# A change to a kernel

A Trainium2 kernel in raw Bass. Each change is traced through the code before it is run; then its result is given, and at the end why.

## The inputs

The reference program's inputs, by name, type and shape:

~~~text
x: float32 [4, 512, 512]
ctx_512: float32 [4, 512, 128]
L0_xattn_W0: float32 [8, 128, 64]
L0_xattn_a_self0: float32 [8, 64]
L0_xattn_a_neigh0: float32 [8, 64]
L0_xattn_b0: float32 [8, 64]
L0_xattn_W1: float32 [8, 512, 64]
L0_xattn_a_self1: float32 [8, 64]
L0_xattn_a_neigh1: float32 [8, 64]
L0_xattn_b1: float32 [8, 64]
L0_ffn_gate_w: float32 [16, 512]
L0_ffn_expert_up_w: float32 [16, 704, 512]
L0_ffn_expert_down_w: float32 [16, 512, 352]
L0_ffn_shared_up_w: float32 [1408, 512]
L0_ffn_shared_down_w: float32 [512, 704]
~~~

## The kernel

This version passes the check below. Parts that the changes do not touch are left out, as marked.

~~~python
import concourse.bass as bass
from concourse import mybir
from contextlib import ExitStack
def gat_then_experts(nc, x, ctxT, W0, as0, an0, b0, W1, as1, an1, b1, gateT, experts, out):
    f32 = mybir.dt.float32
    ALU = mybir.AluOpType
    ACT = mybir.ActivationFunctionType
    AX = mybir.AxisListType
    i32 = mybir.dt.int32
    f32r = mybir.dt.float32r
    G, N, D = x.shape
    P = 128
    NC = N // P
    H, F_IN, O = W0.shape
    KC = D // P
    TT = G * NC
    R = H * NC
# ... lines 18 to 21 left out
    HP = H // 2
    AHEAD_X = 6
    AHEAD_E = 4
    FREE = 2
    T = G * N
    E = gateT.shape[1]
# ... lines 28 to 31 left out
    WL = experts.shape[2]
    DC = 3
    I = (WL - DC * D) // (2 * KC)
    LASTD = I - (DC - 1) * P
    SS = SH * TT
    RS = T * TOPK // P + E - 1
    PADS = P
    UP = KC * 2 * I
# ... lines 40 to 43 left out
    with ctx:
        def sb(name, shape, dt=f32):
            return ctx.enter_context(nc.sbuf_tensor(name, shape, dt))
# ... lines 47 to 51 left out
        ctx_sb = sb("ctx_sb", [P, N])
        w0_sb = sb("w0_sb", [P, 1, H, O])
        with nc.sbuf_tensor("attention", [P, 4 * WL], f32) as attention:
            pass
        split = ctx.enter_context(nc.sbuf_tensor("split", [P, 4 * WL], f32r))
        w_stage = sb("w_stage", [P, 2 * WL])
        at = [0]
        def shared_space(cols):
            at[0] += cols
            return attention[:, at[0] - cols:at[0]]
        w1_sb = shared_space(KC * H * O).rearrange("p (k h o) -> p k h o", k=KC, h=H)
        att_bc = sb("att_bc", [P, 4, H * O])
        b_col = sb("b_col", [P, 2, HP])
        b_neg = sb("b_neg", [P, 2, HP])
        prod = sb("prod", [P, H * O])
        wa = sb("wa", [P, 1 + KC, 2 * H])
        ident = sb("ident", [P, P])
        stats = sb("stats", [P, TT, 6])
# ... lines 70 to 80 stand in the diff
        mx = sb("mx", [P, RING])
        rsum = sb("rsum", [P, RING])
        rec = sb("rec", [P, RING])
# ... lines 84 to 90 stand in the diff
        count_p = sb("count_p", [P, E])
        below = sb("below", [P, E, E])
        token = sb("token", [P, TT])
# ... lines 94 to 99 stand in the diff
        score = sb("score", [P, TT, E])
        rmax = sb("rmax", [P, TT])
        rtot = sb("rtot", [P, TT])
        gtop = sb("gtop", [P, TT, NGR])
        grank = sb("grank", [P, TT, NGR])
        gcmp = sb("gcmp", [P, TT, NGR])
        rank = sb("rank", [P, TT, E])
        cmp = sb("cmp", [P, TT, E])
        sel = sb("sel", [P, TT, E])
# ... lines 109 to 113 left out
        first = sb("first", [P, E])
# ... lines 115 to 144 left out
        sum_sb = ctx_sb
        y_sb = t_sb
        zrow = sb("zrow", [PADS, D])
        xn_rows = nc.dram_tensor("xn_rows", [T + PADS, D], f32, kind="Internal").ap()
        BEFORE_COUNTS = TT // 2 - 1 - TT // 4
        tr_ps = pb("tr_ps", [P, 2, NC, P])
        o_ps = pb("o_ps", [P, 2, N])
        f_ps = pb("f_ps", [P, NC, H * O])
        def hidden_ps(a, b):
            return f_ps[:, 0, a * P:b * P].rearrange("p (c q) -> p c q", q=P)
        w_in = sem("w_in")
        x_in = [sem(f"x_in{g}") for g in range(G)]
        ctx_in = sem("ctx_in")
        t_out = sem("t_out")
        t_in = [sem(f"t_in{i}") for i in range(2)]
# ... lines 160 to 166 left out
        st_done = sem("st_done")
        st_copied = sem("st_copied")
        s_turned = sem("s_turned")
        s_copied = sem("s_copied")
        feat_done = sem("feat_done")
        feat_copied = sem("feat_copied")
        scol_ready = sem("scol_ready")
        head_feat_ready = sem("head_feat_ready")
        x_ready = sem("x_ready")
        z_ready = sem("z_ready")
        e_ready = sem("e_ready")
# ... lines 178 to 185 left out
        hT_ready = sem("hT_ready")
        h_turned = sem("h_turned")
        x2_ready = sem("x2_ready")
# ... lines 189 to 227 left out
        sp_waited, pool_waited, dve_waited, pe_waited = [sem(f"{n}_waited") for n in ("sp", "pool", "dve", "pe")]
        block = ctx.enter_context(nc.Block())
        @block.sync
        def _(sp):
            sp.dma_start(w0_sb[:, 0, :, :], W0.rearrange("h f o -> f h o")).then_inc(w_in, 16)
            for n, a in enumerate((as0, an0, as1, an1)):
                sp.dma_start(att_bc[:, n, :], a.rearrange("h o -> (h o)").partition_broadcast(P)).then_inc(w_in, 16)
            for k in range(KC):
                sp.dma_start(w1_sb[:, k, :, :], W1[:, k * P:(k + 1) * P, :].rearrange("h f o -> f h o")).then_inc(w_in, 16)
            for n, a in enumerate((b0, b1)):
                sp.dma_start(b_col[:, n, :], a.rearrange("(j i) o -> (i o) j", i=2),
                             allow_slow_non_contiguous=True).then_inc(w_in, 16)
            for g in range(G):
                sp.dma_start(x_sb[:, NC * g:NC * (g + 1), :], x_v[:, NC * g:NC * (g + 1), :]).then_inc(x_in[g], 16)
            for u in range(SH):
# ... lines 243 to 262 stand in the diff
            sp.dma_start(out[T:T + PADS, :], zrow[:]).then_inc(pads_out, 16)
            with sp.Fori(0, TT // 2) as j:
                for i in range(2):
                    sp.wait_ge(xn_ready, 2 * j + i + 1)
                    sp.dma_start(xn_rows[bass.ds((2 * j + i) * P, P), :], xg[:, i, :]).then_inc(xn_out[i], 16)
            for i in range(2):
                sp.wait_ge(xn_out[i], 16 * (TT // 2 + 1))
            sp.wait_ge(turned, TT + FREE)
            def load_tile(t, i):
                sp.dma_start(xg[:, i, :], xn_rows[bass.ds(t * P, P), :]).then_inc(tile_in[i], 16)
            def load_expert(e, i, n):
                sp.wait_ge(raw_in, 16 * n)
                sp.sem_inc(sp_waited, 1)
                sp.wait_ge(lo_ready, NP_ * (n - 1))
                sp.dma_start(w_stage[:, i * WL:(i + 1) * WL],
                             experts[bass.ds(e, 1), :, :].rearrange("a p w -> p (a w)")).then_inc(raw_in, 16)
# ... lines 279 to 282 left out
            def store_tile(t, i):
                sp.wait_ge(y_ready, t + 1)
                sp.dma_start(out[bass.ds(t * P, P), :], y_sb[:, i, :]).then_inc(tile_out[i], 16)
            with sp.Fori(0, TT // 2 - 1) as j:
                for i in range(2):
                    sp.wait_ge(turned, TT + 2 * j + i + 1 + FREE)
# ... lines 289 to 292 left out
            with sp.Fori(1, E // 2) as j:
                for i in range(2):
                    load_expert(2 * j + i, i, SH + 2 * j + i)
        @block.gpsimd
        def _(pool):
            nc.gpsimd.memset(ident[:], 0.0).then_inc(setup_pool, 1)
            pool.wait_ge(setup_pool, 1)
            nc.gpsimd.affine_select(out=ident[:], in_=ident[:], compare_op=ALU.not_equal, fill=1.0,
# ... lines 301 to 307 stand in the diff
            nc.gpsimd.memset(zrow[:], 0.0).then_inc(moe_consts, 1)
            pool.wait_ge(moe_set, 2)
            nc.gpsimd.affine_select(out=tri[:], in_=ones[:], compare_op=ALU.is_gt, fill=0.0, base=0,
                                    pattern=[[1, P]], channel_multiplier=-1).then_inc(moe_consts, 1)
            nc.gpsimd.affine_select(out=below[:], in_=below[:], compare_op=ALU.is_gt, fill=0.0, base=0,
                                    pattern=[[1, E], [-1, E]], channel_multiplier=0).then_inc(moe_consts, 1)
            exact = dict(allow_small_or_imprecise_dtypes=True)
            nc.gpsimd.iota(count[:], pattern=[[1, P]], base=0, channel_multiplier=0, **exact).then_inc(moe_consts, 1)
# ... lines 316 to 318 left out
            for i in range(2):
                pool.sem_inc(tile_out[i], 16)
            pool.sem_inc(turned, FREE)
            for i in range(2):
                pool.sem_inc(xn_out[i], 16)
            def sum_step(L, j, s):
                h, c = 2 * j + s // NC, s % NC
                i, slot = (s // NC) % 2, s % RING
                if c == 0:
                    pool.wait_ge(t_in[i], 16 * (HP * L + j + s // RING + 1))
                    pool.wait_ge(scol_ready, H * L + h + 1)
                pool.wait_ge(T_done, R * L + RING * j + s + 1)
                pool.sem_inc(pool_waited, 1)
                nc.gpsimd.tensor_scalar(ring[:, slot, :], t_sb[:, i, :], scol[:, i, c:c + 1], 1.0,
                                        ALU.add, ALU.mult).then_inc(x_ready, 1)
            def head_pair(L, j, last):
                for s in range(RING):
                    if not (last and s + AHEAD_X >= RING):
                        sum_step(L, j, s + AHEAD_X)
                    if s % 2 == 0:
                        pool.wait_ge(rec_ready, R // 2 * L + HP * j + s // 2 + 1)
                        pool.sem_inc(pool_waited, 1)
                    nc.gpsimd.tensor_scalar(ring[:, s, :], ring[:, s, :], rec[:, s:s + 1], 1.0,
                                            ALU.mult, ALU.mult).then_inc(alpha_ready, 1)
            with pool.Fori(0, G) as g:
                for l in range(2):
# ... lines 345 to 347 left out
                    with pool.Fori(0, HP - 1) as j:
                        head_pair(L, j, False)
                    head_pair(L, HP - 1, True)
            pool.wait_ge(x2_ready, G * HP)
# ... lines 352 to 368 left out
            def shared_add(t, i, nth):
                pool.wait_ge(sum_copied, t + 1)
                pool.wait_ge(tile_out[i], 16 * nth + 16)
                pool.sem_inc(pool_waited, 1)
                nc.gpsimd.tensor_tensor(y_sb[:, i, :], sum_sb[:], x_sb[:, bass.ds(t, 1), :].rearrange("p a d -> p (a d)"),
                                        ALU.add).then_inc(y_ready, 1)
            def shared_tile(t, i, nth, first=False):
                shared_gate(2 * t)
                shared_hidden_low(2 * t)
                if not first:
# ... lines 379 to 382 left out
            def gather(r, i, copies):
                pool.wait_ge(turned, 2 * TT + r - 1 + FREE)
                nc.gpsimd.tensor_copy(gidx[:, i:i + 1], idx_tab[:, bass.ds(r, 1)]).then_inc(idx_copied, 1)
                pool.wait_ge(idx_copied, copies)
                pool.sem_inc(pool_waited, 1)
                nc.gpsimd.indirect_dma_start(xg[:, i, :], None, xn_rows, bass.IndirectOffsetOnAxis(ap=gidx[:, i:i + 1], axis=0),
                                             bounds_check=T + PADS - 1, oob_is_err=True).then_inc(xg_in[i], 16)
            def scatter(r, i, copies, first=False):
                nc.gpsimd.tensor_copy(sidx[:, i:i + 1], idx_tab[:, bass.ds(r, 1)]).then_inc(idx_copied, 1)
                if not first:
# ... lines 393 to 395 left out
                pool.sem_inc(pool_waited, 1)
                nc.gpsimd.indirect_dma_start(out, bass.IndirectOffsetOnAxis(ap=sidx[:, i:i + 1], axis=0), y_sb[:, i, :], None,
                                             bounds_check=T + PADS - 1, oob_is_err=True, compute_op=ALU.add).then_inc(added, 16)
            shared_x_low(0, 0)
            shared_tile(0, 0, 0, first=True)
            with pool.Fori(0, TT // 2 - 1) as j:
# ... lines 402 to 416 left out
            scatter(0, 0, 5, first=True)
            gather(4, 0, 6)
            scatter(1, 1, 7)
            with pool.Fori(1, (RS - 5) // 2) as j:
# ... lines 421 to 430 left out
        def _(act):
# ... lines 432 to 434 left out
            def exp_step(L, r, slot):
                act.wait_ge(e_ready, R * L + r + 1)
                nc.scalar.activation(ring[:, slot, :], ring[:, slot, :], ACT.Exp, bias=mx[:, slot:slot + 1], scale=-1.0,
                                     accum_out=rsum[:, slot:slot + 1]).then_inc(p_ready, 1)
            def elu_parts_step(L, l, j, i):
                half = slice(O * i, O * i + O)
                act.wait_ge(mixed, H * L + 2 * j + i + 1)
                if i == 0:
                    act.wait_ge(hT_ready, HP * L + j + 1)
                nc.scalar.activation(pos[half, :], o_ps[half, i, :], ACT.Relu, bias=b_col[half, l, bass.ds(j, 1)])
                nc.scalar.activation(neg[half, :], o_ps[half, i, :], ACT.Relu, scale=-1.0,
                                     bias=b_neg[half, l, bass.ds(j, 1)]).then_inc(parts_ready, 1)
                if i == 1:
                    act.wait_ge(parts_ready, H * L + 2 * j + 2 + FREE)
                    nc.scalar.activation(neg[:], neg[:], ACT.Exp, scale=-1.0).then_inc(elu_parts, 1)
            def head_pair(L, l, j, first, last):
                for s in range(RING):
                    r = RING * j + s
                    act.wait_ge(T_done, R * L + r + 1 + RING)
                    c = s % NC
                    nc.scalar.activation(eT[:, s // NC, :, c * P:(c + 1) * P], tr_ps[:, s % 2, :, :], ACT.Copy).then_inc(evac_done, 1)
                    if c == 0 and not first:
# ... lines 457 to 473 stand in the diff
                act.wait_ge(turned, n + 1 + FREE)
                nc.scalar.activation(xT[i], tr_ps[:, i, :, :], ACT.Copy).then_inc(xT_ready, 1)
            for u in range(SH):
                act.wait_ge(raw_in, 16 * (u + 1))
                for a, b in PIECES:
                    nc.scalar.activation(split[:, 2 * u * WL + a:2 * u * WL + b], w_stage[:, u * WL + a:u * WL + b], ACT.Copy).then_inc(hi_ready, 1)
                with act.Fori(0, TT // 4) as j:
                    for i in range(2):
# ... lines 482 to 484 left out
            def split_high(i, p):
                a, b = PIECES[p]
                nc.scalar.activation(split[:, bass.ds(i * 2 * WL + a, b - a)], w_stage[:, bass.ds(i * WL + a, b - a)], ACT.Copy).then_inc(hi_ready, 1)
            def silu(s):
                act.wait_ge(up_done, s + 1)
                nc.scalar.activation(sg[:], o_ps[:, 0, 0:I], ACT.Silu).then_inc(silu_done, 1)
            def x_high(n, i):
                act.wait_ge(turned, TT + n + 1 + FREE)
                nc.scalar.activation(xT_hi[:, i, :, :], tr_ps[:, i, :, :], ACT.Copy).then_inc(xT_ready, 1)
            def hidden_high(s):
                act.wait_ge(hid_turned, s + 1)
                nc.scalar.activation(hidT_hi[:, 0:DC - 1, :], hidden_ps(0, DC - 1), ACT.Copy)
                nc.scalar.activation(hidT_hi[0:LASTD, DC - 1, :], f_ps[0:LASTD, 0, (DC - 1) * P:DC * P], ACT.Copy).then_inc(hidT_ready, 1)
            def shared_silu(s):
                act.wait_ge(up_done, s + 1)
                nc.scalar.activation(sg[:], o_ps[:, 0, 0:I], ACT.Silu)
                nc.scalar.activation(up_sb, o_ps[:, 1, 0:I], ACT.Copy).then_inc(silu_done, 1)
            def shared_x(t, i):
                act.wait_ge(turned, TT + t + 1 + FREE)
# ... lines 504 to 511 left out
            def shared_sum(t, first=False):
                act.wait_ge(down_done, SH * (t + 1))
                if not first:
                    act.wait_ge(y_ready, t)
                nc.scalar.activation(sum_sb[:], f_ps[:, 2, :], ACT.Copy).then_inc(sum_copied, 1)
            def shared_tile(t, i, first=False):
                shared_silu(2 * t)
                shared_hidden(2 * t)
                if not isinstance(t, int) or t > 0:
                    shared_sum(t - 1, first)
# ... lines 522 to 526 left out
            shared_tile(1, 1, first=True)
            shared_tile(2, 0)
            with act.Fori(1, TT // 2 - 1) as j:
# ... lines 530 to 542 left out
            def slot(r, i, last=False):
# ... lines 544 to 547 left out
                new = act.value_load(ctl[0:1, 2, bass.ds(r, 1)], min_val=0, max_val=1)
                with act.If(new):
                    expert = act.value_load(ctl[0:1, 0, bass.ds(r, 1)], min_val=0, max_val=E - 1)
# ... lines 551 to 563 left out
            with act.Fori(0, (RS - 1) // 2) as j:
# ... lines 565 to 568 left out
        def _(dve):
# ... lines 570 to 574 left out
            dve.wait_ge(w_in, 16 * (1 + KC + 6))
            for l, w in ((0, w0_sb), (1, w1_sb)):
                for k in range(w.shape[1]):
                    for n in range(2):
                        then(nc.vector.tensor_tensor(prod[:], w[:, k, :, :].rearrange("p h o -> p (h o)"),
                                                     att_bc[:, 2 * l + n, :], ALU.mult))
                        then(nc.vector.tensor_reduce(out=wa[:, l + k, n * H:(n + 1) * H],
                                                     in_=prod[:].rearrange("p (h o) -> p h o", h=H),
# ... lines 583 to 595 left out
            def score_step(L, j, k):
                s = 2 * k
                dve.wait_ge(x_ready, R * L + RING * j + s + 2)
                nc.vector.scalar_tensor_tensor(ring[:, s:s + 2, :], ring[:, s:s + 2, :], SLOPE,
                                               ring[:, s:s + 2, :], ALU.mult, ALU.min).then_inc(z_ready, 1)
                dve.wait_ge(z_ready, R // 2 * L + HP * j + k + 1)
                dve.sem_inc(dve_waited, 1)
                for m in range(2):
                    nc.vector.tensor_tensor_reduce(
                        out=ring[:, s + m, :], in0=ring[:, s + m, :], in1=nmask[:, (s + m) % NC, :],
                        scale=1.0, scalar=3.0e38, op0=ALU.add, op1=ALU.min,
                        accum_out=mx[:, s + m:s + m + 1]).then_inc(e_ready, 1)
            def reciprocal_step(L, j, k):
# ... lines 609 to 639 stand in the diff
                                            mv[:, bass.ds(t, 1), 0:1].rearrange("p a d -> p (a d)"),
                                            rstd[:, bass.ds(t, 1)], ALU.subtract, ALU.mult).then_inc(mask_step, 1)
# ... lines 642 to 670 stand in the diff
                ins.then_inc(route_step, 1)
                return steps[0]
            def after(n):
                dve.wait_ge(route_step, n)
            def wide(ap, n):
                return ap.unsqueeze(len(ap.shape)).to_broadcast(list(ap.shape) + [n])
            dve.wait_ge(x2_ready, G * HP)
            for t in range(TT):
                n = step(nc.vector.bn_stats(stats[:, t, :], x_sb[:, t, :]))
# ... lines 680 to 686 left out
            with dve.Fori(0, TT // 2) as j:
                for i in range(2):
                    t = 2 * j + i
                    dve.wait_ge(turned, t - 1 + FREE)
                    dve.wait_ge(xn_out[i], 16 * j + 16)
                    nc.vector.tensor_scalar(xg[:, i, :], x_sb[:, bass.ds(t, 1), :].rearrange("p a d -> p (a d)"),
                                            mv[:, bass.ds(t, 1), 0:1].rearrange("p a d -> p (a d)"),
                                            rstd[:, bass.ds(t, 1)], ALU.subtract, ALU.mult).then_inc(xn_ready, 1)
            dve.wait_ge(moe_consts, MC)
            dve.wait_ge(logits_done, TT)
            logits = f_ps[:, 3, 0:TT * E].rearrange("p (t e) -> p t e", e=E)
# ... lines 698 to 703 left out
            def ranks(out_, in_, scratch, n):
                last = step(nc.vector.memset(out_, 0.0))
                for f in range(n):
# ... lines 707 to 710 left out
                    last = step(nc.vector.tensor_tensor(out_, out_, scratch, ALU.add))
# ... lines 712 to 727 left out
            after(step(nc.vector.tensor_copy(load[:], f_ps[:, 1, 0:E])))
# ... lines 729 to 732 left out
            after(step(nc.vector.tensor_reduce(out=first[:], in_=sq[:], op=ALU.add, axis=AX.X)))
            after(step(nc.vector.tensor_scalar(first_row[:], first[:], float(P), None, ALU.mult)))
            after(step(nc.vector.tensor_tensor(place[:], f_ps[:, 3, 0:TT * E].rearrange("p (t e) -> p t e", e=E),
# ... lines 736 to 760 left out
            after(step(nc.vector.tensor_tensor(owner[:], wide(count[0:1, 0:RS], E), first[0:1, :].unsqueeze(1).to_broadcast([1, RS, E]), ALU.is_ge)))
# ... lines 762 to 771 left out
            after(step(nc.vector.tensor_scalar(idx_f[:], f_ps[:, 1, 0:RS], pad_row[:, 0:1], None, ALU.add)))
            step(nc.vector.tensor_copy(w_tab[:], f_ps[:, 1, RS:2 * RS]))
# ... lines 774 to 776 left out
            def split_low(i, p, count_before):
                a, b = PIECES[p]
                dve.wait_ge(hi_ready, count_before + p + 1)
                nc.vector.tensor_tensor(split[:, bass.ds((i * 2 + 1) * WL + a, b - a)], w_stage[:, bass.ds(i * WL + a, b - a)],
                                        split[:, bass.ds(i * 2 * WL + a, b - a)].bitcast(f32), ALU.subtract).then_inc(lo_ready, 1)
            def gate(r):
                dve.wait_ge(silu_done, SS + r + 1)
                nc.vector.tensor_tensor(hid[:], sg[:], o_ps[:, 1, 0:I], ALU.mult).then_inc(hid_ready, 1)
# ... lines 785 to 787 left out
            def hidden_low(r):
                dve.wait_ge(hidT_ready, SS + r + 1)
                nc.vector.tensor_tensor(hidT_lo[:, 0:DC - 1, :], hidden_ps(0, DC - 1), hidT_hi[:, 0:DC - 1, :].bitcast(f32), ALU.subtract)
                nc.vector.tensor_tensor(hidT_lo[0:LASTD, DC - 1, :], f_ps[0:LASTD, 0, (DC - 1) * P:DC * P],
                                        hidT_hi[0:LASTD, DC - 1, :].bitcast(f32), ALU.subtract).then_inc(hidT_split, 1)
            def weigh(r, i, first=False):
                dve.wait_ge(down_done, SS + r + 1)
                if first:
# ... lines 796 to 798 left out
                nc.vector.tensor_scalar(y_sb[:, i, :], f_ps[:, 2, :], w_tab[:, bass.ds(r, 1)], None, ALU.mult).then_inc(y_ready, 1)
            def shared_add_last():
                dve.wait_ge(down_done, SS)
                dve.wait_ge(tile_out[1], 16 * (TT // 2))
                nc.vector.tensor_tensor(y_sb[:, 1, :], f_ps[:, 2, :], x_sb[:, TT - 1, :], ALU.add).then_inc(y_ready, 1)
            def slot(r, i, first=False, last=False):
                def weigh_before():
                    if first and i == 0:
                        shared_add_last()
                    else:
                        weigh(r - 1, 1 - i, first=first)
# ... lines 810 to 814 left out
                new = dve.value_load(ctl[0:1, 2, bass.ds(r, 1)], min_val=0, max_val=1)
                with dve.If(new):
                    expert = dve.value_load(ctl[0:1, 0, bass.ds(r, 1)], min_val=0, max_val=E - 1)
# ... lines 818 to 835 left out
            slot(0, 0, first=True)
            slot(1, 1, first=True)
            with dve.Fori(1, (RS - 1) // 2) as j:
# ... lines 839 to 843 left out
        def _(pe):
            pe.wait_ge(consts, 1)
            pe.wait_ge(w_in, 16 * (1 + KC + 6))
            pe.wait_ge(wa_ready, 1)
            def transpose_step(L, j, s, wait_copy=True):
                r = RING * j + s
                pe.wait_ge(alpha_ready, R * L + r + 1)
                if wait_copy:
                    pe.wait_ge(evac_done, R * L + r - 1)
                for m in range(NC):
                    last = nc.tensor.transpose(tr_ps[:, s % 2, m, :], ring[:, s % RING, m * P:(m + 1) * P], ident[:])
                last.then_inc(T_done, 1)
            def mix_step(L, h, i, m):
                if m == 0:
                    pe.wait_ge(evac_done, R * L + NC * h + NC)
                    pe.wait_ge(head_feat_ready, H * L + h + 1)
                    pe.wait_ge(parts_ready, H * L + h - 1 + FREE)
                done = nc.tensor.matmul(o_ps[O * i:O * i + O, i, :], head_feat[:, i, m, :], eT[:, i, m, :],
                                        start=(m == 0), stop=(m == NC - 1))
                if m == NC - 1:
                    done.then_inc(mixed, 1)
            def head_pair(L, j, last):
                for s in range(RING):
# ... lines 867 to 911 stand in the diff
                    pe.wait_ge(xn_ready, 2 * j + i + 1)
                    for k in range(KC):
                        last = nc.tensor.transpose(tr_ps[:, i, k, :], xg[:, i, k * P:(k + 1) * P], ident[:])
                    last.then_inc(turned, 1)
                for i in range(2):
                    pe.wait_ge(xT_ready, 2 * j + i + 1)
                    for k in range(KC):
                        last = nc.tensor.matmul(f_ps[:, 3, bass.ds((2 * j + i) * E, E)], xT[i][:, k, :], gate_sb[:, k, :],
                                                start=(k == 0), stop=(k == KC - 1))
                    last.then_inc(logits_done, 1)
            def counts():
                pe.wait_ge(moe_consts, MC)
                pe.wait_ge(sel_ready, 1)
                nc.tensor.matmul(f_ps[:, 3, 0:E], tri[:], sel[:, 0, :], start=True, stop=True)
                nc.tensor.matmul(f_ps[:, 3, E:TT * E], tri[:], sel[:, 1:TT, :].rearrange("p t e -> p (t e)"), start=True, stop=False)
                for t in reversed(range(TT - 1)):
                    nc.tensor.matmul(f_ps[:, 3, (t + 1) * E:TT * E].rearrange("p (t e) -> p t e", e=E), ones[:],
                                     sel[:, t:t + 1, :].to_broadcast([P, TT - 1 - t, E]), start=False, stop=(t == 0))
                for t in range(TT):
                    last = nc.tensor.matmul(f_ps[:, 1, 0:E], ones[:], sel[:, t, :], start=(t == 0), stop=(t == TT - 1))
                last.then_inc(counted, 1)
            def enter(t, i, first=False, last=False):
                pe.wait_ge(entry_ready, t + 1)
                for k in range(TOPK):
                    done = nc.tensor.matmul(f_ps[:, 1, 0:2 * RS], row_hot[:, i, k, :],
                                            entry[:, i, k, :, :].rearrange("p a s -> p (a s)"),
                                            start=(first and k == 0), stop=(last and k == TOPK - 1))
                done.then_inc(entered, 1)
            def turn(n, i, arrived, count):
                pe.wait_ge(arrived, count)
                for k in range(KC):
                    last = nc.tensor.transpose(tr_ps[:, i, k, :], xg[:, i, k * P:(k + 1) * P], ident[:])
                last.then_inc(turned, 1)
            def up(n, i, s, half):
                pe.wait_ge(xT_split, n + 1)
                for part in range(2):
                    for k in range(KC):
                        at = half * 2 * WL + (2 * k + part) * I
                        hi, lo = split[:, bass.ds(at, I)], split[:, bass.ds(at + WL, I)]
                        nc.tensor.matmul(o_ps[:, part, 0:I], xT_hi[:, i, k, :], hi, start=(k == 0), stop=False)
                        nc.tensor.matmul(o_ps[:, part, 0:I], xT_hi[:, i, k, :], lo, start=False, stop=False)
                        last = nc.tensor.matmul(o_ps[:, part, 0:I], xT_lo[:, i, k, :], hi, start=False, stop=(k == KC - 1))
                last.then_inc(up_done, 1)
            def down(s, half, free, first=True, final=True, load=lambda: None):
# ... lines 956 to 958 left out
                for c in range(DC):
                    rows = P if c < DC - 1 else LASTD
# ... lines 961 to 963 left out
                    hi, lo = split[0:rows, bass.ds(at, D)], split[0:rows, bass.ds(at + WL, D)]
                    nc.tensor.matmul(f_ps[:, 2, :], hidT_hi[0:rows, c, :], hi, start=(first and c == 0), stop=False)
                    nc.tensor.matmul(f_ps[:, 2, :], hidT_hi[0:rows, c, :], lo, start=False, stop=False)
                    last = nc.tensor.matmul(f_ps[:, 2, :], hidT_lo[0:rows, c, :], hi, start=False, stop=(final and c == DC - 1))
                last.then_inc(down_done, 1)
                return loaded
            def turn_hidden(s):
                pe.wait_ge(hid_ready, s + 1)
                for c in range(DC):
                    rows = P if c < DC - 1 else LASTD
                    last = nc.tensor.transpose(f_ps[0:rows, 0, c * P:(c + 1) * P], hid[:, c * P:c * P + rows], ident[:])
# ... lines 975 to 977 left out
            def shared_down(t, u, **load):
                if u == 0 and (not isinstance(t, int) or t > 0):
                    pe.wait_ge(sum_copied, t)
                return down(2 * t + u, u, None, first=(u == 0), final=(u == 1), **load)
# ... lines 982 to 1005 left out
            with pe.Fori(1, BEFORE_COUNTS) as j:
# ... lines 1007 to 1009 left out
            def enters(first, final=False):
                def between(t, i, u):
                    enter(2 * (t - (2 * BT + 1)) + u, u, first and i == 0 and u == 0, final and i == 1 and u == 1)
                return between
            tile_pair(BT, enters(True))
            with pe.Fori(BT + 1, TT // 2 - 2) as j:
# ... lines 1016 to 1018 left out
            def expert_of(r):
                return pe.value_load(ctl[0:1, 0, bass.ds(r, 1)], min_val=0, max_val=E - 1)
# ... lines 1021 to 1037 left out
            with pe.Fori(0, (RS - 3) // 2) as j:
# ... lines 1039 to 1054 left out
def kernel(**inputs):
# ... lines 1056 to 1060 left out
    P, D, I, E = 128, 512, 352, 16
# ... lines 1062 to 1069 left out
    for u in range(2):
        rows = slice(u * I, (u + 1) * I)
        units.append((np.concatenate([a["shared_up_w"][0:S][rows], a["shared_up_w"][S:2 * S][rows]]),
                      a["shared_down_w"][:, rows]))
# ... lines 1074 to 1078 left out
    args = [nc.dram_tensor(f"in_{n}", v.shape, mybir.dt.from_np(v.dtype), kind="ExternalInput").ap() for n, v in arrays.items()]
    T = a["x"].shape[0] * a["x"].shape[1]
    out = nc.dram_tensor("out_rows", (T + P, D), mybir.dt.float32, kind="ExternalOutput").ap()
# ... lines 1082 to 1084 left out
~~~

## The check

Each version is built for the chip and then run in the instruction-level simulator with its race detector on. The run must end, and the outputs must be finite and agree with the reference within bounds. A version can fail by a data race, a semaphore race, a deadlock, NaN or inf, wrong values, a read of memory that it has not written, or a refusal by the build. The simulator fills memory that was never written with NaN and refuses most reads of bytes that still belong to an earlier tile.

## Change 1, to the kernel above

~~~diff
--- before.py
+++ after.py
@@ -70,11 +70,11 @@
         mv = sb("mv", [P, TT, 2])
         rstd = sb("rstd", [P, TT])
         nmask = shared_space(NC * N).rearrange("p (c n) -> p c n", c=NC)
-        feat = shared_space(NC * H * O).rearrange("p (c n) -> p c n", c=NC)
+        feat_odd = shared_space(NC * H * O).rearrange("p (c n) -> p c n", c=NC)
         head_feat = sb("head_feat", [P, 2, NC, O])
         hT = shared_space(KC * N).rearrange("p (c n) -> p c n", c=KC)
         st_sb = sb("st_sb", [2 * H, N])
-        negs = sb("negs", [P, NC, H])
+        negs = sb("negs", [P, 2, NC, H])
         scol = sb("scol", [P, 2, NC])
         t_sb = sb("t_sb", [P, 2, N])
         ring = shared_space(RING * N).rearrange("p (s n) -> p s n", n=N)
@@ -84,7 +84,7 @@
         eT = shared_space(2 * NC * N).rearrange("p (i c n) -> p i c n", i=2, n=N)
         pos = sb("pos", [P, N])
         neg = sb("neg", [P, N])
-        t_rows = nc.dram_tensor("t_rows", [H, N], f32, kind="Internal").ap()
+        t_rows = nc.dram_tensor("t_rows", [2, H, N], f32, kind="Internal").ap()
         tri = sb("tri", [P, P])
         ones = sb("ones", [P, P])
         count = sb("count", [P, P])
@@ -94,6 +94,9 @@
         pad_row = sb("pad_row", [P, 1])
         gate_sb = sb("gate_sb", [P, KC, E])
         xg = sb("xg", [P, 2, D])
+        with nc.sbuf_tensor("feat_even", [P, NC, H * O], f32) as feat_even:
+            pass
+        feats = (feat_even, feat_odd)
         xT_hi = sb("xT_hi", [P, 2, KC, P], f32r)
         xT = [a[:].rearrange("p (k q) -> p k q", k=KC) for a in (pos, neg)]
         xT_lo = sb("xT_lo", [P, 2, KC, P], f32r)
@@ -243,20 +246,40 @@
                 if u:
                     sp.wait_ge(raw_in, 16 * u)
                 sp.dma_start(w_stage[:, u * WL:(u + 1) * WL], experts[E + u, :, :]).then_inc(raw_in, 16)
-            with sp.Fori(0, G) as g:
-                sp.wait_ge(feat_done, 2 * g + FREE)
+            def load_context(g):
                 sp.dma_start(ctx_sb[:], ctxT[bass.ds(g, 1), :, :].rearrange("a f n -> f (a n)")).then_inc(ctx_in, 16)
+            def rows_out(L, l):
+                sp.wait_ge(st_copied, L + 1)
+                sp.dma_start(t_rows[l], st_sb[H:2 * H, :]).then_inc(t_out, 16)
+                sp.wait_ge(t_out, 16 * L + 16)
+            def row_in(L, l, h, i):
+                if not (isinstance(L, int) and L == 0 and isinstance(h, int)):
+                    sp.wait_ge(x_ready, R * L + NC * (h - 1))
+                sp.dma_start(t_sb[:, i, :], t_rows[l, bass.ds(h, 1), :].rearrange("a n -> (a n)").partition_broadcast(P)).then_inc(t_in[i], 16)
+            def graph(g, last=False):
                 for l in range(2):
                     L = 2 * g + l
-                    sp.wait_ge(st_copied, L + 1)
-                    sp.dma_start(t_rows, st_sb[H:2 * H, :]).then_inc(t_out, 16)
-                    sp.wait_ge(t_out, 16 * L + 16)
-                    for i in range(2):
-                        sp.dma_start(t_sb[:, i, :], t_rows[i, :].partition_broadcast(P)).then_inc(t_in[i], 16)
+                    if l == 1:
+                        rows_out(L, 1)
+                        for i in range(2):
+                            row_in(L, 1, i, i)
+                        if not last:
+                            sp.wait_ge(feat_done, L)
+                            load_context(g + 1)
                     with sp.Fori(1, HP) as j:
                         for i in range(2):
-                            sp.wait_ge(x_ready, R * L + NC * (2 * j + i - 1))
-                            sp.dma_start(t_sb[:, i, :], t_rows[bass.ds(2 * j + i, 1), :].rearrange("a n -> (a n)").partition_broadcast(P)).then_inc(t_in[i], 16)
+                            row_in(L, l, 2 * j + i, i)
+                if not last:
+                    rows_out(L + 1, 0)
+                    for i in range(2):
+                        row_in(L + 1, 0, i, i)
+            load_context(0)
+            rows_out(0, 0)
+            for i in range(2):
+                row_in(0, 0, i, i)
+            with sp.Fori(0, G - 1) as g:
+                graph(g)
+            graph(G - 1, last=True)
             sp.dma_start(gate_sb[:], gateT.rearrange("(k p) e -> p k e", p=P)).then_inc(gate_in, 16)
             sp.wait_ge(moe_consts, MC)
             sp.dma_start(xn_rows[T:T + PADS, :], zrow[:]).then_inc(pads_out, 16)
@@ -301,7 +324,6 @@
                                     base=0, pattern=[[-1, P]], channel_multiplier=1).then_inc(consts, 1)
             pool.sem_inc(T_done, RING)
             pool.sem_inc(parts_ready, FREE)
-            pool.sem_inc(feat_done, FREE)
             pool.sem_inc(hT_ready, 1)
             nc.gpsimd.memset(ones[:], 1.0).then_inc(moe_set, 1)
             nc.gpsimd.memset(below[:], 1.0).then_inc(moe_set, 1)
@@ -457,17 +479,29 @@
                         elu_parts_step(L, l, j - 1, s // NC)
                     if not (last and s + AHEAD_E >= RING):
                         exp_step(L, r + AHEAD_E, (s + AHEAD_E) % RING)
-            with act.Fori(0, G) as g:
+            def graph(g, last=False):
                 for l in range(2):
                     L = 2 * g + l
-                    for s in range(AHEAD_E):
-                        exp_step(L, s, s)
+                    if l == 1:
+                        for s in range(AHEAD_E):
+                            exp_step(L, s, s)
                     head_pair(L, l, 0, True, False)
                     with act.Fori(1, HP - 1) as j:
                         head_pair(L, l, j, False, False)
                     head_pair(L, l, HP - 1, False, True)
                     elu_parts_step(L, l, HP - 1, 0)
+                    if l == 1 and not last:
+                        exp_step(L + 1, 0, 0)
+                        exp_step(L + 1, 1, 1)
                     elu_parts_step(L, l, HP - 1, 1)
+                if not last:
+                    exp_step(L + 1, 2, 2)
+                    exp_step(L + 1, 3, 3)
+            for s in range(AHEAD_E):
+                exp_step(0, s, s)
+            with act.Fori(0, G - 1) as g:
+                graph(g)
+            graph(G - 1, last=True)
             act.wait_ge(var2_done, 1)
             nc.scalar.activation(rstd[:], rstd[:], ACT.Sqrt).then_inc(std2_done, 1)
             def copy_turned(n, i):
@@ -609,31 +643,36 @@
                 s = (2 * k) % RING
                 dve.wait_ge(p_ready, R * L + RING * j + 2 * k + 2)
                 nc.vector.reciprocal(rec[:, s:s + 2], rsum[:, s:s + 2]).then_inc(rec_ready, 1)
-            def column_step(h, i):
-                nc.vector.tensor_copy(scol[:, i, :], negs[:, :, bass.ds(h, 1)].rearrange("p c a -> p (c a)")).then_inc(scol_ready, 1)
-            def weight_step(L, h, i):
+            def column_step(l, h, i):
+                nc.vector.tensor_copy(scol[:, i, :], negs[:, l, :, bass.ds(h, 1)].rearrange("p c a -> p (c a)")).then_inc(scol_ready, 1)
+            def weight_step(L, l, h, i):
                 dve.wait_ge(parts_ready, H * L + h - 1 + FREE)
-                nc.vector.tensor_copy(head_feat[:, i, :, :], feat[:, :, bass.ds(O * h, O)]).then_inc(head_feat_ready, 1)
+                nc.vector.tensor_copy(head_feat[:, i, :, :], feats[l][:, :, bass.ds(O * h, O)]).then_inc(head_feat_ready, 1)
             def elu_step(L, j):
                 dve.wait_ge(elu_parts, HP * L + j + 1)
                 nc.vector.scalar_tensor_tensor(hT[:, bass.ds(j, 1), :].rearrange("p a n -> p (a n)"), neg[:], -1.0, pos[:],
                                                ALU.add, ALU.add).then_inc(hT_ready, 1)
-            def head_pair(L, j, first, last):
+            def head_pair(L, l, j, first, last, after_scores=lambda: None, before_weights=lambda: None):
                 for k in range(1, HP):
                     score_step(L, j, k)
                     reciprocal_step(L, j, k - 1)
                     if k % 2 == 1 and not last:
-                        column_step(2 * j + k // 2 + 2, k // 2)
+                        column_step(l, 2 * j + k // 2 + 2, k // 2)
+                    if k == 1:
+                        after_scores()
                     if k == 1 and not first:
-                        weight_step(L, 2 * j - 1, 1)
+                        weight_step(L, l, 2 * j - 1, 1)
                     if k == 3:
-                        weight_step(L, 2 * j, 0)
+                        before_weights()
+                        weight_step(L, l, 2 * j, 0)
                 if not last:
                     score_step(L, j + 1, 0)
                 reciprocal_step(L, j, HP - 1)
                 if not first:
                     elu_step(L, j - 1)
-            with dve.Fori(0, G) as g:
+            def mask(g, before):
+                if before:
+                    dve.wait_ge(e_ready, R * 2 * g)
                 for c in range(NC):
                     t = NC * g + c
                     nc.vector.tensor_scalar(nmask[:, c, :], x_sb[:, bass.ds(t, 1), :].rearrange("p a d -> p (a d)"),
@@ -642,29 +681,62 @@
                 for c in range(NC):
                     dve.wait_ge(mask_step, 2 * NC * g + c + 1)
                     nc.vector.tensor_scalar(nmask[:, c, :], nmask[:, c, :], -1.0, -MASK, ALU.add, ALU.mult).then_inc(mask_step, 1)
-                for l in range(2):
-                    L = 2 * g + l
-                    dve.wait_ge(st_done, L + 1)
-                    nc.vector.tensor_copy(st_sb[:], o_ps[0:2 * H, 0, :]).then_inc(st_copied, 1)
-                    dve.wait_ge(s_turned, L + 1)
-                    nc.vector.tensor_copy(negs[:], o_ps[:, 1, 0:NC * 2 * H].rearrange("p (c h) -> p c h", c=NC)[:, :, 0:H]).then_inc(s_copied, 1)
-                    dve.wait_ge(s_copied, L + 1)
-                    for i in range(2):
-                        column_step(i, i)
-                    dve.wait_ge(feat_done, L + 1 + FREE)
-                    nc.vector.tensor_copy(feat[:], f_ps[:]).then_inc(feat_copied, 1)
-                    dve.wait_ge(feat_copied, L + 1)
-                    score_step(L, 0, 0)
-                    head_pair(L, 0, True, False)
-                    with dve.Fori(1, HP - 1) as j:
-                        head_pair(L, j, False, False)
-                    head_pair(L, HP - 1, False, True)
-                    weight_step(L, H - 1, 1)
-                    elu_step(L, HP - 1)
+            def copy_terms(L, before):
+                dve.wait_ge(st_done, L + 1)
+                if before:
+                    dve.wait_ge(t_out, 16 * L)
+                nc.vector.tensor_copy(st_sb[:], f_ps[0:2 * H, 3, :]).then_inc(st_copied, 1)
+            def copy_columns(L, l):
+                dve.wait_ge(s_turned, L + 1)
+                nc.vector.tensor_copy(negs[:, l, :, :], f_ps[:, 2, 0:NC * 2 * H].rearrange("p (c h) -> p c h", c=NC)[:, :, 0:H]).then_inc(s_copied, 1)
+                dve.wait_ge(s_copied, L + 1)
+                for i in range(2):
+                    column_step(l, i, i)
+            def copy_features(L, l):
+                dve.wait_ge(feat_done, L + 1)
+                nc.vector.tensor_copy(feats[l][:], f_ps[:]).then_inc(feat_copied, 1)
+                dve.wait_ge(feat_copied, L + 1)
+            def add_residual(g):
                 for j in range(HP):
                     dve.wait_ge(h_turned, HP * g + j + 1)
                     xt = x_sb[:, bass.ds(NC * g, NC), j * P:(j + 1) * P]
                     nc.vector.tensor_tensor(xt, xt, f_ps[:, j, :].rearrange("p (c q) -> p c q", c=NC), ALU.add).then_inc(x2_ready, 1)
+            def graph(g, first=False, last=False):
+                L = 2 * g
+                head_pair(L, 0, 0, True, False, after_scores=(lambda: None) if first else (lambda: add_residual(g - 1)))
+                with dve.Fori(1, HP - 1) as j:
+                    head_pair(L, 0, j, False, False)
+                head_pair(L, 0, HP - 1, False, True)
+                weight_step(L, 0, H - 1, 1)
+                elu_step(L, HP - 1)
+                L = 2 * g + 1
+                copy_terms(L, True)
+                copy_columns(L, 1)
+                score_step(L, 0, 0)
+                head_pair(L, 1, 0, True, False, before_weights=lambda: copy_features(L, 1))
+                with dve.Fori(1, HP - 1) as j:
+                    head_pair(L, 1, j, False, False)
+                if not last:
+                    copy_terms(L + 1, True)
+                head_pair(L, 1, HP - 1, False, True)
+                weight_step(L, 1, H - 1, 1)
+                if not last:
+                    copy_columns(L + 1, 0)
+                    mask(g + 1, True)
+                    score_step(L + 1, 0, 0)
+                elu_step(L, HP - 1)
+                if not last:
+                    copy_features(L + 1, 0)
+            copy_terms(0, False)
+            copy_columns(0, 0)
+            mask(0, False)
+            score_step(0, 0, 0)
+            copy_features(0, 0)
+            graph(0, first=True)
+            with dve.Fori(1, G - 1) as g:
+                graph(g)
+            graph(G - 1, last=True)
+            add_residual(G - 1)
             steps = [0]
             def step(ins):
                 steps[0] += 1
@@ -867,45 +939,91 @@
                     if not (last and s + NC >= RING):
                         transpose_step(L, j, s + NC)
                     mix_step(L, 2 * j + s // NC, s // NC, s % NC)
-            with pe.Fori(0, G) as g:
-                for l in range(2):
-                    L = 2 * g + l
-                    w = w0_sb if l == 0 else w1_sb
-                    K = 1 if l == 0 else KC
-                    def lhs(k):
-                        return ctx_sb[:] if l == 0 else hT[:, k, :]
-                    if l == 0:
-                        pe.wait_ge(ctx_in, 16 * g + 16)
-                    else:
-                        for k in range(K - 1):
-                            pe.wait_ge(hT_ready, HP * (L - 1) + k + 2)
-                            for c in range(NC):
-                                nc.tensor.matmul(f_ps[:, c, :], lhs(k)[:, c * P:(c + 1) * P],
-                                                 w[:, k, :, :].rearrange("p h o -> p (h o)"), start=(k == 0), stop=False)
-                        pe.wait_ge(hT_ready, HP * (L - 1) + K + 1)
-                    for k in range(K):
-                        last = nc.tensor.matmul(o_ps[0:2 * H, 0, :], wa[:, l + k, :], lhs(k), start=(k == 0), stop=(k == K - 1))
-                    last.then_inc(st_done, 1)
-                    for c in range(NC):
-                        last = nc.tensor.matmul(f_ps[:, c, :], lhs(K - 1)[:, c * P:(c + 1) * P],
-                                                w[:, K - 1, :, :].rearrange("p h o -> p (h o)"), start=(K == 1), stop=True)
-                    last.then_inc(feat_done, 1)
-                    pe.wait_ge(st_copied, L + 1)
-                    pe.sem_inc(pe_waited, 1)
-                    for c in range(NC):
-                        last = nc.tensor.transpose(o_ps[:, 1, c * 2 * H:(c + 1) * 2 * H], st_sb[:, c * P:(c + 1) * P], ident[0:2 * H, 0:2 * H])
-                    last.then_inc(s_turned, 1)
-                    for s in range(NC):
-                        transpose_step(L, 0, s, wait_copy=s >= 2)
-                    with pe.Fori(0, HP - 1) as j:
-                        head_pair(L, j, False)
-                    head_pair(L, HP - 1, True)
+            def rows(w, k):
+                return w[:, k, :, :].rearrange("p h o -> p (h o)")
+            def terms_turned(L):
+                pe.wait_ge(st_copied, L + 1)
+                pe.sem_inc(pe_waited, 1)
+                for c in range(NC):
+                    last = nc.tensor.transpose(f_ps[:, 2, c * 2 * H:(c + 1) * 2 * H], st_sb[:, c * P:(c + 1) * P], ident[0:2 * H, 0:2 * H])
+                last.then_inc(s_turned, 1)
+            def terms_even(g):
+                pe.wait_ge(ctx_in, 16 * g + 16)
+                if not (isinstance(g, int) and g == 0):
+                    pe.wait_ge(feat_copied, 2 * g)
+                nc.tensor.matmul(f_ps[0:2 * H, 3, :], wa[:, 0, :], ctx_sb[:], start=True, stop=True).then_inc(st_done, 1)
+            def features_even(g):
+                terms_turned(2 * g)
+                for c in range(2):
+                    nc.tensor.matmul(f_ps[:, c, :], ctx_sb[:, c * P:(c + 1) * P], rows(w0_sb, 0), start=True, stop=True)
+                nc.tensor.matmul(f_ps[:, 3, :], ctx_sb[:, 3 * P:4 * P], rows(w0_sb, 0), start=True, stop=True)
+            def features_even_rest(g):
+                pe.wait_ge(s_copied, 2 * g + 1)
+                nc.tensor.matmul(f_ps[:, 2, :], ctx_sb[:, 2 * P:3 * P], rows(w0_sb, 0), start=True, stop=True).then_inc(feat_done, 1)
+            def features_odd(g, first):
+                L = 2 * g + 1
+                if not first:
+                    pe.wait_ge(x2_ready, HP * g)
+                def terms(k):
+                    return nc.tensor.matmul(f_ps[0:2 * H, 3, :], wa[:, 1 + k, :], hT[:, k, :], start=(k == 0), stop=(k == KC - 1))
+                def features(c, k):
+                    return nc.tensor.matmul(f_ps[:, c, :], hT[:, k, c * P:(c + 1) * P], rows(w1_sb, k), start=(k == 0), stop=(k == KC - 1))
+                for k in range(KC - 1):
+                    pe.wait_ge(hT_ready, HP * (L - 1) + k + 2)
+                    terms(k)
+                for k in range(KC - 1):
+                    features(0, k)
+                pe.wait_ge(hT_ready, HP * (L - 1) + KC + 1)
+                terms(KC - 1).then_inc(st_done, 1)
+                features(0, KC - 1)
+                terms_turned(L)
+                for k in range(KC):
+                    features(1, k)
+                pe.wait_ge(s_copied, L + 1)
+                for c in (2, 3):
+                    for k in range(KC):
+                        last = features(c, k)
+                last.then_inc(feat_done, 1)
+            def nodes_back(g, last):
+                if not last:
+                    pe.wait_ge(feat_copied, 2 * g + 3)
                 for j in range(HP):
                     pe.wait_ge(hT_ready, HP * (2 * g + 1) + j + 2)
                     for c in range(NC):
-                        last = nc.tensor.transpose(f_ps[:, j, c * P:(c + 1) * P], hT[:, j, c * P:(c + 1) * P], ident[:])
-                    last.then_inc(h_turned, 1)
-                pe.wait_ge(x2_ready, HP * (g + 1))
+                        done = nc.tensor.transpose(f_ps[:, j, c * P:(c + 1) * P], hT[:, j, c * P:(c + 1) * P], ident[:])
+                    done.then_inc(h_turned, 1)
+            def graph(g, first=False, last=False):
+                L = 2 * g
+                for s in range(NC):
+                    transpose_step(L, 0, s, wait_copy=s >= 2)
+                if not first:
+                    nodes_back(g - 1, False)
+                with pe.Fori(0, HP - 1) as j:
+                    head_pair(L, j, False)
+                head_pair(L, HP - 1, True)
+                features_odd(g, first)
+                L = 2 * g + 1
+                for s in range(NC):
+                    transpose_step(L, 0, s, wait_copy=s >= 2)
+                head_pair(L, 0, False)
+                if not last:
+                    terms_even(g + 1)
+                with pe.Fori(1, HP - 1) as j:
+                    head_pair(L, j, False)
+                if not last:
+                    features_even(g + 1)
+                head_pair(L, HP - 1, True)
+                if not last:
+                    features_even_rest(g + 1)
+            terms_even(0)
+            features_even(0)
+            features_even_rest(0)
+            graph(0, first=True)
+            with pe.Fori(1, G - 1) as g:
+                graph(g)
+            graph(G - 1, last=True)
+            nodes_back(G - 1, True)
+            pe.wait_ge(x2_ready, HP * G)
             pe.wait_ge(gate_in, 16)
             with pe.Fori(0, TT // 2) as j:
                 for i in range(2):
~~~

### Trace

**Step 1. The diff, hunk by hunk.**
- SBUF names: `feat` becomes `feat_odd` in the same shared space; `negs` becomes [P,2,NC,H].
- DRAM: `t_rows` becomes [2,H,N].
- `feat_even` [P,NC,H*O] is opened and closed just before `xT_hi`.
- SP: `load_context`, `rows_out`, `row_in`, `graph`; semaphores `t_out`, `t_in`, `ctx_in`, `feat_done`, `x_ready`.
- Pool: the pre-increment `pool.sem_inc(feat_done, FREE)` goes.
- ACT: the first four `exp_step` calls of an even layer move into the previous graph's tail.
- DVE: hooks `after_scores` and `before_weights`; `mask`, `copy_terms`, `copy_columns`, `copy_features`, `add_residual` become functions in a new order.
- PE: attention terms move from `o_ps` to `f_ps` banks 2 and 3; `nodes_back` moves into the next graph, after four transposes.

**Step 2. Sizes.** `f_ps[:, 3, ...]` and the eight PSUM banks fit N = 512, so NC = 4. D = 512 and P = 128 give KC = 4. `head_pair` covers heads `2 * j + s // NC` over RING slots, so RING = 8. Each pair runs score steps k = 0..HP-1 on two slots each, so HP = 4, H = 8, R = 32. These agree with `R // 2 * L + HP * j + k + 1`, since 16 score steps make a layer.

**Step 3. `feat_even`.** It takes 4*512*4 = 8192 bytes per partition. `xT_hi` and `xT_lo` take 4096 each, and follow it. Are they live together? `xT_hi` is written by `shared_x` and `x_high` after `turned` passes TT, in the expert phase, and `feat_even` is last read by `weight_step(L, 0, H - 1, 1)` of the last graph. `copy_features` writes it before any `weight_step` reads it. No overlap in time.

**Step 4. SP and t_rows.** `row_in` waits for `R * L + NC * (h - 1)`. For L = 1, h = 0 that is 28, so head 6 of layer 0, the last user of slot 0, has been read. For h = 1 it is 32, which frees slot 1. `copy_terms(L, True)` waits for `t_out` 16*L before rewriting `st_sb`, so the earlier row DMA has landed. `load_context(g + 1)` waits `feat_done` = 2g+1, which fits the removed pre-increment: one increment per layer, and the even layer's features are the last use of `ctx_sb`.

**Step 5. PSUM banks.** Can PE overwrite a bank DVE still reads? `terms_even` writes bank 3 after `feat_copied` 2g. `features_even` writes 0, 1, 3 only after `st_copied`, while DVE may read bank 2; the rest waits for `s_copied`. `features_odd` waits `x2_ready` HP*g. `nodes_back(g-1, False)` waits `feat_copied` 2g+1, the even layer's copy. The Trainium skill's PSUM page makes collisions a matter of bank and quadrant, and these waits separate the engines on that basis.

**Step 6. mask and the tail of a graph.** `mask(g + 1, True)` waits for `e_ready` R*2*(g+1), after every read of `nmask` by the odd layer. The tail then runs `score_step(L + 1, 0, 0)` before `elu_step(L, HP - 1)`. ACT puts two `exp_step` calls of L+1 before the second `elu_parts_step`; they need `e_ready` 1 and 2 of the new layer, which that score step gives before DVE blocks on `elu_parts`. Pool's sums for it need `scol_ready`, from `copy_columns` just before. This tail makes progress.

**Step 7. Start of the second graph: can `add_residual` finish where it was placed?** With g = 1, L = 2, `graph` calls `head_pair(L, 0, 0, True, False, after_scores=...)`, the hook being `add_residual(0)`. DVE order at k = 1:
- `score_step(L, 0, 1)`
- `reciprocal_step(L, 0, 0)`, which brings `rec_ready` to 16*2 + 1 = 33
- `column_step`
- `if k == 1: after_scores()`

`add_residual(0)` begins with `dve.wait_ge(h_turned, HP * g + j + 1)`, here 1. The next reciprocal, `reciprocal_step(L, 0, 1)`, comes at k = 2, after the hook.

**Step 8. Who gives `h_turned`.** Only `nodes_back` increments it. In PE's `graph(1)`, the order is `for s in range(NC): transpose_step(L, 0, s, wait_copy=s >= 2)` and then `if not first: nodes_back(g - 1, False)`. So PE must issue the transposes of s = 0, 1, 2, 3 first. For s = 2, `pe.wait_ge(alpha_ready, R * L + r + 1)` asks 64 + 3 = 67.

**Step 9. Who gives `alpha_ready` 67.** Pool's `head_pair` at s = 2 first waits `rec_ready` at `R // 2 * L + HP * j + s // 2 + 1` = 32 + 0 + 1 + 1 = 34. DVE has given 33. The 34th is `reciprocal_step(L, 0, 1)`, behind the blocked `add_residual`. The other engines cannot supply it: Pool stops at alpha 66, PE stops at s = 2.

**Step 10. Could an escape exist?** A pre-increment of `rec_ready` or `alpha_ready` could loosen the count. The printed pre-increments are on `T_done`, `parts_ready`, `hT_ready`, `tile_out`, `turned` and `xn_out`; lines 316 to 318 are left out, but the wait formulas carry no offset for either semaphore, whereas padded ones show `+ FREE` or `+ RING`. A queue does not pass a blocked wait: PE's reordering is limited to pulling weight loads ahead, as the Trainium skill's TensorE page says, and a transpose stays in order. The cycle is DVE (`h_turned`), PE (`alpha_ready`), Pool (`rec_ready`), back to DVE.

**Step 11. Is it reached on every schedule?** `graph(0, first=True)` has an empty hook and skips `nodes_back`, so it runs through. The code peels graph 0 and graph G-1, so G is at least 2, and graph 1 is always entered with `first=False`. The cycle depends on program order only.

**Step 12. Weighing.** The buffers and banks examined before that point are ordered by the quoted waits, and no earlier race was found in graph 0. The new placement of the residual at k = 1, against four transposes ahead of `nodes_back`, needs two reciprocals where one is available. The forecast is a hang early in the second graph.

Verdict before the run: it deadlocks (chance of passing: 4 in 100).

### Result

The version deadlocked.

~~~text
DeadlockException: Deadlock detected!
simulate(): machine quiescent with 7 timeline(s) still parked — deadlock:
  Core 0: DVE waits for PE, PE waits for PL, PL waits for DVE.
  The program has branches, so an instruction said to be still to come may never run.
  Core 0: DVE is stuck at I-9341 (FusedRegOps, just before kernel.py:703): h_turned (Sem136) is 0 and must be >= 1. PE I-5834 (Matmult, kernel.py:993) would add 1, but comes 16 instructions after I-5804, where PE is stuck; 11 more instructions would add to it.
  Core 0: PE is stuck at I-5804 (EventSemaphore, just before kernel.py:926): alpha_ready (Sem129) is 66 and must be >= 67. PL I-524 (TensorScalarPtr, kernel.py:363) adds 1 on each pass of its loop, and PL is stuck in that loop at I-555; 31 more instructions would add to it.
  Core 0: PL is stuck at I-555 (EventSemaphore, just before kernel.py:363): rec_ready (Sem128) is 33 and must be >= 34. DVE I-3185 (Reciprocal, kernel.py:645) adds 1 on each pass of its loop, and DVE is stuck in that loop at I-9341; 47 more instructions would add to it.
  Core 0: SP is stuck at I-9187 (FusedRegOps, just before kernel.py:258): x_ready (Sem124) is 73 and must be >= 76. PL I-470 (TensorScalarPtr, kernel.py:354) adds 1 on each pass of its loop, and PL is stuck in that loop at I-555; 31 more instructions would add to it.
  Core 0: ACT is stuck at I-1175 (Activation, kernel.py:459): e_ready (Sem126) is 68 and must be >= 69. DVE I-9682 (ISA, kernel.py:638) adds 1 on each pass of its loop, and DVE is stuck in that loop at I-9341; 93 more instructions would add to it.
~~~

## Trying a fix

Steps 7 to 9 found it: `h_turned` 0, `alpha_ready` 66 of 67 and `rec_ready` 33 of 34 are that cycle. The hook must follow `reciprocal_step(L, 0, 1)`; k = 2 supplies it, and PE's transposes stay ahead of `nodes_back`.

~~~diff
--- before.py
+++ after.py
@@ -659,5 +659,5 @@
                     if k % 2 == 1 and not last:
                         column_step(l, 2 * j + k // 2 + 2, k // 2)
-                    if k == 1:
+                    if k == 2:
                         after_scores()
                     if k == 1 and not first:
~~~

At k = 2 `rec_ready` is 34, enough for `alpha_ready` 67 and 68. Score step 2 gives `e_ready` 69 and 70, so ACT copies slots 0 and 1, the `evac_done` that slots 2 and 3 need. PE reaches `nodes_back`, whose `feat_copied` and `hT_ready` waits are met. `hT` is rewritten only later, after the `h_turned` waits. Graph 0's order is unchanged. The main risk is a race from graph 1 on that the hang hid. Chance of passing: 88 in 100.

The patched version passed the check.

The run confirms that the patched version has no deadlock and passes the check; it was not run on a chip. The patch cures the fault: the residual stays inside the second graph's start, one `k` later. Score step 2 and `reciprocal_step(L, 0, 1)` no longer come behind the residual, while score step 3 still does. The text before the run is loose about ACT: slot 0's copy comes before `exp_step(L, 4, 4)` and did not need `e_ready` 69. Only slot 1's copy, and with it the `evac_done` of 66 that slot 3's transpose waits for, stands behind that wait. So with the hook at k = 1 the transpose of s = 3 would also have been held, through ACT, and putting the hook after score step 2 clears that too. Calling `nodes_back` before the transpose of s = 2 would also break the cycle.

## Why change 1 failed

The rule, from the code's waits and the message, is that an in-order stream cannot pass its own blocked wait. Before the change PE turned `hT` at the graph's end and DVE added the residual right after its last `elu_step`, so no work of the next graph stood between them. A chip would hang too (not run): by the skill pages the DVE and Pool queues are strict FIFO, and PE pulls only weight loads ahead.

The trace in hindsight. The forecast was right, and steps 7 to 9 decided it.

Step 10 is false in "padded ones show `+ FREE` or `+ RING`". `hT_ready` is padded by 1 and waited on as `HP * (L - 1) + k + 2`, `xn_out` is padded by 16 and waited on as `16 * j + 16`, and Pool's `T_done` wait carries no `+ RING`. So a plain formula did not prove an unpadded semaphore. Step 10 also left lines 316 to 318 open; the message's counts for `rec_ready` and `alpha_ready` match unpadded semaphores and settle that doubt.

Step 6 rests partly on Pool lines left out; the message's `e_ready` of 68 shows that the tail was passed. Step 9's word "first" is loose: at s = 2 Pool runs `sum_step(L, j, s + AHEAD_X)` before its `rec_ready` wait, as the message's `x_ready` of 64 + 9 = 73 shows, and this changes no count in the ring.

To carry over. When work of a previous iteration is interleaved into the next one on two engines, compare the position on each: everything the producer must wait for before its increment has to be available from what the consumer, and the engines between them, issue before the matching wait.
